# A change to a kernel

A Trainium2 kernel in raw Bass. Each change is traced through the code before it is run; then its result is given, and at the end why.

## The inputs

From the reference program:

~~~python
kernel_name = 'mk_adaln_d2_jaxref_r8_f7e1dc'
~~~

The reference program's inputs, by name, type and shape:

~~~text
L0_attn_hidden_states: float32 [2, 1024, 256]
L0_attn_in_proj_w: float32 [1024, 256]
L0_attn_conv_w: float32 [512, 4]
L0_attn_conv_b: float32 [512]
L0_attn_x_proj_w: float32 [48, 512]
L0_attn_dt_proj_w: float32 [512, 16]
L0_attn_dt_proj_b: float32 [512]
L0_attn_A_log: float32 [512, 16]
L0_attn_D: float32 [512]
L0_attn_out_proj_w: float32 [256, 512]
L0_ffn_router_w: float32 [8, 256]
L0_ffn_gate_w: float32 [8, 688, 256]
L0_ffn_up_w: float32 [8, 688, 256]
L0_ffn_down_w: float32 [8, 256, 688]
L0_c: float32 [2, 256]
L0_wmod: float32 [256, 1536]
L1_attn_Wq: float32 [3, 256, 256]
L1_attn_Wk: float32 [3, 256, 256]
L1_attn_Wv: float32 [3, 256, 256]
L1_attn_fc_w: float32 [256, 256]
L1_attn_fc_b: float32 [256]
L1_ffn_norm1_w: float32 [256]
L1_ffn_norm2_w: float32 [256]
L1_ffn_wq: float32 [256, 2048]
L1_ffn_wk: float32 [256, 512]
L1_ffn_wv: float32 [256, 512]
L1_ffn_wo: float32 [2048, 256]
L1_ffn_gate_w: float32 [256, 8]
L1_ffn_w1: float32 [8, 256, 512]
L1_ffn_w3: float32 [8, 256, 512]
L1_ffn_w2: float32 [8, 512, 256]
L1_c: float32 [2, 256]
L1_wmod: float32 [256, 1536]
~~~

## The kernel

This version passes the check below. Parts that the changes do not touch are left out, as marked.

~~~python
from contextlib import ExitStack, contextmanager
import numpy as np
import concourse.bass as bass
from concourse import mybir
P = 128
F32 = mybir.dt.float32
BF16 = mybir.dt.bfloat16
F32R = mybir.dt.float32r
I32 = mybir.dt.int32
U32 = mybir.dt.uint32
ALU = mybir.AluOpType
ACT = mybir.ActivationFunctionType
AX_X = mybir.AxisListType.X
B, L, D = 2, 1024, 256
NT = B * L // P
TB = L // P
KC = D // P
EPS = 1e-5
DI, NS, DTR, DC = 512, 16, 16, 4
CD = DI // P
EXP = 8
# ... lines 22 to 28 left out
        self.eng, self.sem, self.base, self.n = eng, sem, 0, 0
# ... lines 30 to 49 left out
def flat(ap):
    return ap.rearrange("p a b -> p (a b)")
def dve_rstd(dve, own, src, nrm, g, turn, rms, landed=None):
    st, mean, var, sd, rstd, t = nrm
    for j in range(NT):
        if landed is not None and j % 4 == 0:
            dve.wait_ge(landed[j // 4], 16)
        own.mark(dve.bn_stats(st[:, j, :], src[:, j, :]))
    own.wait()
    own(dve.tensor_tensor(mean[:, :], st[:, :, 1], st[:, :, 4], ALU.add))
    own(dve.tensor_tensor(t[:, :], st[:, :, 1], st[:, :, 4], ALU.subtract))
    own(dve.scalar_tensor_tensor(t[:, :], t[:, :], 0.25, t[:, :], ALU.mult, ALU.mult))
    own(dve.tensor_tensor(var[:, :], st[:, :, 2], st[:, :, 5], ALU.add))
    own(dve.scalar_tensor_tensor(var[:, :], var[:, :], 1.0 / D, t[:, :], ALU.mult, ALU.add))
    own(dve.tensor_scalar(mean[:, :], mean[:, :], 0.5, None, ALU.mult))
    if rms:
        own(dve.tensor_tensor(t[:, :], mean[:, :], mean[:, :], ALU.mult))
        own(dve.tensor_tensor(var[:, :], var[:, :], t[:, :], ALU.add))
    dve.tensor_scalar(var[:, :], var[:, :], EPS, None, ALU.add).then_inc(g.s_var, 1)
    dve.wait_ge(g.s_sd, g.norms + turn)
    own(dve.reciprocal(rstd[:, :], sd[:, :]))
    own(dve.tensor_tensor(t[:, :], var[:, :], rstd[:, :], ALU.mult))
    own(dve.tensor_tensor(t[:, :], t[:, :], rstd[:, :], ALU.mult))
    own(dve.tensor_scalar(t[:, :], t[:, :], -0.5, 1.5, ALU.mult, ALU.add))
    own(dve.tensor_tensor(rstd[:, :], rstd[:, :], t[:, :], ALU.mult))
def act_sqrt(act, nrm, g, turn):
    st, mean, var, sd, rstd, t = nrm
    act.wait_ge(g.s_var, g.norms + turn)
    act.activation(sd[:, :], var[:, :], ACT.Sqrt).then_inc(g.s_sd, 1)
# ... lines 79 to 86 left out
def modulation(nc, g, c_in, wmod, c_next, wmod_next, hidden, ident_in):
    ctx = ExitStack()
    with ctx:
        sb = lambda n, s, d=F32: ctx.enter_context(nc.sbuf_tensor(f"m_{n}", s, d))
        def sem(n):
            s = ctx.enter_context(nc.semaphore(f"m_{n}"))
            g.spent.append(s)
            return s
# ... lines 95 to 98 left out
        s_mm, s_raw, s_own, s_row, s_rowed, s_fit, s_kept = (sem(n) for n in ("mm", "raw", "own", "row", "rowed", "fit", "kept"))
        mod, ps = g.mod, g.ps
# ... lines 101 to 118 left out
        def _(act):
# ... lines 120 to 123 left out
            for b in range(B):
                act.wait_ge(s_mm, b + 1)
                act.activation(mod[:, b, :], ps[:, 4 * b:4 * b + 3, :].rearrange("p a n -> p (a n)"),
                               ACT.Copy).then_inc(s_raw, 1)
            for n, bank in enumerate((3, 7, 0)):
                act.wait_ge(s_row, n + 1)
                act.activation(later[:, n * 512:(n + 1) * 512], ps[0:B, bank, :], ACT.Copy).then_inc(s_rowed, 1)
# ... lines 131 to 168 left out
def mamba(nc, g, w_in, conv_w, conv_b, xproj, dtw, dtb, a_log, dskip, w_out):
    ctx = ExitStack()
    with ctx:
        sb = lambda n, s, d=F32: ctx.enter_context(nc.sbuf_tensor(f"mb_{n}", s, d))
        x, mod, ps, ident, nrm = g.x, g.mod, g.ps, g.ident, g.nrm
        def sem(n):
            s = ctx.enter_context(nc.semaphore(f"mb_{n}"))
            g.spent.append(s)
            return s
        st, mean, var, sd, rstd, t_unused = nrm
# ... lines 179 to 186 stand in the diff
        xn = [two(dg[:, 0:2, :]), two(dg[:, 4:6, :])]
        hT = [dg[:, 2:4, :], bb[:, 12:14, :]]
        win = bb[:, 14:16, :]
        xa = [[bb[:, 8 + k, :] for k in range(CD)], [dg[:, 12 + k, :] for k in range(CD)]]
        dtv = [[ud[:, 0, 1, :], ud[:, 1, 1, :], bb[:, 6, :], bb[:, 7, :]], [dg[:, 8 + k, :] for k in range(CD)]]
        uv = [[ud[:, 0, 0, :], ud[:, 1, 0, :]] + xa[0][2:], xa[1]]
        low_v = [[bb[:, k, :] for k in range(CD)], [dg[:, 4 + k, :] for k in range(CD)]]
# ... lines 194 to 204 stand in the diff
        dram = lambda n, s: nc.dram_tensor(f"mb_{n}", s, F32, kind="Internal").ap()
        d_u, d_dt, d_xa, d_z, d_g = (dram(n, [BK, P, L]) for n in ("du", "ddt", "dxa", "dz", "dgat"))
        d_b, d_c, d_dg = dram("db_rows", [B, NS, L]), dram("dc_rows", [NS, L]), dram("ddiag", [NS, P, L])
        s_in, s_win, s_own, s_am = sem("in"), sem("win"), sem("own"), sem("am")
# ... lines 209 to 214 stand in the diff
        s_cout = sem("cout")
        s_ctp, s_ct, s_dg, s_dgout = sem("ctp"), sem("ct"), sem("dg"), sem("dgout")
        s_dgfull = [sem(f"dgfull{n}") for n in range(4)]
        s_ud, s_xz, s_gout = [sem("ud0"), sem("ud1")], sem("xz"), sem("gout")
        s_bb, s_dgin = [sem(f"bb{q}") for q in range(NS // 2)], [sem(f"dgin{q}") for q in range(NS // 2)]
        s_da, s_dbx, s_h, s_tp, s_ht, s_y = sem("da"), sem("dbx"), sem("h"), sem("tp"), sem("ht"), sem("y")
        s_skip, s_gated, s_gin, s_op, s_res = sem("skip"), sem("gated"), sem("gin"), sem("op"), sem("res")
        block = ctx.enter_context(nc.Block())
        def pair(i):
            return flat(ps[:, 2 * i:2 * i + 2, :])
        PAIR = {"x": (2, 3, 0, 2, 3, 0, 2, 3), "dt": (1, 0, 1, 0, 3, 1, 0, 2), "z": (3, 1, 0, 2, 3, 1, 0, 2), "narrow": (1, 2)}
# ... lines 226 to 228 left out
        def _(sp):
            sp.dma_start(win, w_in.rearrange("(k p) n -> p k n", p=P)).then_inc(s_win, 16)
            loads = [(cw[:, :, :], conv_w.rearrange("(k p) n -> p k n", p=P)), (cb[:, :], conv_b), (db[:, :], dtb),
                     (dsk[:, :], dskip), (am[:, :, :], a_log.rearrange("(k p) n -> p k n", p=P)),
                     (wx, xproj.rearrange("(k p) n -> p k n", p=P)), (wdt, dtw)]
# ... lines 234 to 238 left out
            def spill_xa(b, k):
                sp.wait_ge(s_xa, b * CD + k + 1)
                sp.dma_start(d_xa[b * CD + k], xa[b][k]).then_inc(s_xaout[b], 16)
# ... lines 242 to 249 stand in the diff
            def place_words(q):
                flat_dg = d_dg.rearrange("n p l -> n (p l)")
                with nc.allow_non_contiguous_dma(reason="only the diagonals"):
                    sp.dma_start(flat_dg[:, q * P:q * P + (P - 1) * (L + 1) + 1:L + 1],
                                 d_c[:, q * P:(q + 1) * P]).then_inc(s_dgout, 16)
            def load_ud(kk):
                sp.wait_ge(s_dbx, (kk - 1) * NS)
                sp.wait_ge(s_da, (kk - 1) * NS)
# ... lines 258 to 262 left out
            def load_xz(kk):
                if kk > 0:
                    sp.wait_ge(s_gated, kk)
                    sp.dma_start(d_g[kk - 1], xz[:, 0, :]).then_inc(s_gout, 16)
                    sp.wait_ge(s_gout, 16 * kk)
                sp.dma_start(xz[:, 0, :], d_xa[kk]).then_inc(s_xz, 16)
                if kk > 0:
                    sp.dma_start(xz[:, 1, :], d_z[kk]).then_inc(s_xz, 16)
            def load_rows(b, q):
                if b > 0:
                    sp.wait_ge(s_dbx, (b * CD - 1) * NS + 2 * q + 2)
                with nc.allow_non_contiguous_dma(reason="one row for all partitions"):
                    sp.dma_start(bb[:, 2 * q:2 * q + 2, :], d_b[b, 2 * q:2 * q + 2, :].rearrange(
                        "(a n) l -> a n l", a=1).to_broadcast([P, 2, L])).then_inc(s_bb[q], 16)
            def load_diag(b, q):
                if b > 0:
                    sp.wait_ge(s_y, (b * CD - 1) * NS + 2 * q + 2)
# ... lines 280 to 291 left out
            for j in range(NS):
                spill_diag(j)
                if j in (4, 7):
                    spill_xa(1, 2 + (j == 7))
                if j == 12:
# ... lines 297 to 302 stand in the diff
            spill_z(1)
            spill_dt(0, 2)
# ... lines 305 to 311 left out
            sp.wait_ge(s_ip, BK + CD)
            for landed in s_dgfull:
                sp.wait_ge(landed, 16 * NS // 4)
# ... lines 315 to 324 left out
            sp.wait_ge(s_sp, BK)
# ... lines 326 to 335 left out
            sp.wait_ge(s_u, BK)
            load_diag(0, 4)
            sp.wait_ge(s_ip, 2 * BK)
# ... lines 339 to 349 left out
            for kk in range(1, BK):
# ... lines 351 to 361 left out
                if kk in (1, 2):
                    if kk == 1:
                        sp.wait_ge(s_cout, 16)
# ... lines 365 to 374 left out
            sp.wait_ge(s_gin, 16 * BK)
        @block.vector
        def _(dve):
# ... lines 378 to 383 left out
            def conv(i):
                k = i % CD
                dve.wait_ge(s_tap, i + 1)
                for tap in range(DC - 1):
                    late = DC - 1 - tap
                    ins = dve.scalar_tensor_tensor(xc[:, i % 2, late:L], pair(PAIR["x"][i])[:, 0:L - late], cw[:, k, tap:tap + 1],
                                                   xc[:, i % 2, late:L], ALU.mult, ALU.add)
                    if tap < DC - 2:
# ... lines 392 to 397 stand in the diff
                dve.scalar_tensor_tensor(low_v[i // CD][i % CD], dtv[i // CD][i % CD], -2.0, pair(PAIR["dt"][i]),
                                         ALU.mult, ALU.add).then_inc(s_low, 1)
            def steps(i):
# ... lines 401 to 405 left out
                dve.tensor_tensor(uv[b][k], dtv[b][k], xa[b][k], ALU.mult).then_inc(s_u, 1)
            normalised(0)
            dve.wait_ge(s_cols, 1)
# ... lines 409 to 416 stand in the diff
            conv(7)
# ... lines 418 to 424 stand in the diff
                steps(i)
            def skip(kk):
                dve.wait_ge(s_y, (kk + 1) * NS)
                dve.wait_ge(s_xz, 32 * kk + 16)
                for half in range(2):
                    cut = slice(half * 512, (half + 1) * 512)
                    dve.scalar_tensor_tensor(xz[:, 0, cut], xz[:, 0, cut], dsk[:, kk % CD:kk % CD + 1], ps[:, 6 + half, :],
                                             ALU.mult, ALU.add).then_inc(s_skip, 1)
            for at in range(NIT):
                kk, n = at // NS, at % NS
# ... lines 435 to 438 left out
                dve.tensor_tensor_scan(h[:, at % 2, :], pair(at % 2), dbx[:, at % 2, :], 0.0, ALU.mult, ALU.add).then_inc(s_h, 1)
                if n == 1 and kk > 0:
                    skip(kk - 1)
            skip(BK - 1)
# ... lines 443 to 460 stand in the diff
                    act.wait_ge(s_tr, 4 * b + q + 1)
                    col = b * 2 * KC + q // 2
# ... lines 463 to 471 left out
            def activated(i):
                act.wait_ge(s_conv, i + 1)
                act.activation(xa[i // CD][i % CD], xc[:, i % 2, :], ACT.Silu).then_inc(s_xa, 1)
# ... lines 475 to 482 left out
            def gate(i):
                act.wait_ge(s_ip, BK + i + 1)
                if i == 0:
                    for landed in s_dgfull:
                        act.wait_ge(landed, 16 * NS // 4)
# ... lines 488 to 491 left out
                act.activation(zr[i], pair(PAIR["z"][i]), ACT.Silu).then_inc(s_z, 1)
# ... lines 493 to 501 left out
            tap(4)
            activated(3)
# ... lines 504 to 512 stand in the diff
            activated(6)
            activated(7)
# ... lines 515 to 520 left out
            for i in range(CD, BK):
                gate(i)
            act.wait_ge(s_am, 2)
            act.wait_ge(s_z, BK)
            def decay(at):
# ... lines 526 to 532 left out
                act.activation(pair(at % 2), ud[:, kk % 2, 1, :], ACT.Exp, scale=am[:, kk % CD, n:n + 1]).then_inc(s_da, 1)
            decay(0)
            decay(1)
            for at in range(NIT):
                for half in range(2):
                    act.wait_ge(s_tp, 2 * at + half + 1)
                    if at >= 2:
                        act.wait_ge(s_y, at - 1)
# ... lines 541 to 546 stand in the diff
            for j in range(NS):
                n = (j + 2) % NS
                if 4 <= j < NS - 2:
                    pool.wait_ge(s_dgfull[j % 4], 16 * (j // 4))
                if j == NS - 2:
                    pool.wait_ge(s_tr, 4)
                pool.tensor_tensor((stage[j % 4] if j < NS - 2 else dg[:, n, :]).rearrange("p (q c) -> p q c", q=TB), over(ident[:, :], TB),
                                   spread(ct[:, n::NS], P), ALU.mult).then_inc(s_dg, 1)
            for at in range(NIT):
# ... lines 556 to 566 left out
                pool.tensor_tensor(dbx[:, at % 2, :], ud[:, kk % 2, 0, :], bb[:, n, :], ALU.mult).then_inc(s_dbx, 1)
                if n == 3 and kk > 0:
# ... lines 569 to 571 left out
                    pool.tensor_tensor(xz[:, 0, :], xz[:, 0, :], xz[:, 1, :], ALU.mult).then_inc(s_gated, 1)
        @block.tensor
        def _(pe):
            def modulated():
                for b in range(B):
                    for q, which in enumerate((CA, SA)):
                        for k in range(KC):
                            n = (b * 2 + q) * KC + k
                            tr = pe.transpose(ps[:, 6 + n // 4, (n % 4) * P:(n % 4 + 1) * P],
                                              mod[:, b, which * D + k * P:which * D + (k + 1) * P], ident[:, :])
                tr.then_inc(s_cols, 1)
            def turned(b):
                pe.wait_ge(s_xn, b + 1)
                for q in range(4):
                    if b > 0:
                        pe.wait_ge(s_hT, 4 + q - 1 if q >= 2 else 4)
                    for j in range(4):
                        tr = pe.transpose(ps[:, q if b == 0 else 2 + q % 2, j * P:(j + 1) * P],
                                          xn[b][:, 4 * (q % 2) + j, (q // 2) * P:(q // 2 + 1) * P], ident[:, :])
                    tr.then_inc(s_tr, 1)
# ... lines 592 to 597 left out
            def inner(i):
                if i >= 3:
                    pe.wait_ge(s_conv, i - 2)
                if i == 0:
                    pe.wait_ge(s_win, 16)
                    pe.wait_ge(s_hT, 4)
                if i == CD:
# ... lines 605 to 610 stand in the diff
                    pe.wait_ge(s_low, CD + i + 1)
                else:
                    pe.wait_ge(s_z, i - CD + 1)
                product(i // CD, CD + i % CD, PAIR["z"][i])
            def narrow(b, k):
                if b == 0 and k == 0:
                    pe.wait_ge(s_in, 16 * 7)
                    pe.wait_ge(s_hT, 8)
                if b == 1 and k == 0:
# ... lines 620 to 639 stand in the diff
                    pe.wait_ge(s_conv, 8)
                elif i in (2, 3):
                    pe.wait_ge(s_low, i - 1)
# ... lines 643 to 650 stand in the diff
            inner(0)
            inner(1)
            inner(2)
# ... lines 654 to 656 left out
            narrow(0, 0)
            narrow(0, 1)
# ... lines 659 to 676 left out
            pe.wait_ge(s_z, BK)
            def turn_state(at):
                pe.wait_ge(s_h, at + 1)
                for half in range(2):
                    if at >= 1:
                        pe.wait_ge(s_ht, 2 * (at - 1) + half + 1)
                    for q in range(4):
                        c = (4 * half + q) * P
                        tr = pe.transpose(ps[:, 4 + half, q * P:(q + 1) * P], h[:, at % 2, c:c + P], ident[:, :])
                    tr.then_inc(s_tp, 1)
            def sum_state(at):
                kk, n = at // NS, at % NS
                if kk == 0 and n == 0:
                    pe.wait_ge(s_dg, NS)
# ... lines 691 to 700 left out
                mm.then_inc(s_y, 1)
# ... lines 702 to 706 left out
            pe.wait_ge(s_gin, 16 * BK)
            pe.wait_ge(s_gated, BK)
            for j in range(NT):
                if j >= 8:
                    pe.wait_ge(s_res, j - 7)
                b = j // TB
                for k in range(CD):
# ... lines 714 to 719 stand in the diff
    def __call__(self, shape, dtype=F32):
        n = 1
        for s in shape:
            n *= s
        words = n // 2 if dtype == BF16 else n
        v = self.ap[:, self.at:self.at + words]
        self.at += words
# ... lines 727 to 731 left out
        return v.rearrange("p (" + " ".join(names) + ") -> p " + " ".join(names), **dict(zip(names[:-1], shape[:-1])))
def spread(ap, n):
    p, d = ap.shape
# ... lines 735 to 741 stand in the diff
    ctx = ExitStack()
    with ctx:
        sb = lambda n, s, d=F32: ctx.enter_context(nc.sbuf_tensor(f"e{layer}_{n}", s, d))
        sem = lambda n: g.moe_sems[n]
        x, mod, ps, ident = g.x, g.mod, g.ps, g.ident
# ... lines 747 to 752 left out
        S = SLOT_TILES
        W = D + EXP
        RING = 4
        NG = NT // 4
        ROWS = B * L
# ... lines 758 to 760 left out
        nrm = g.nrm
# ... lines 762 to 774 left out
        sg, hh, yo = c([F]), c([F]), c([2, D])
# ... lines 776 to 789 left out
        slotf, tilef, inf = sb("slotf", [P, 2 * NT]), sb("tilef", [P, 2 * NT]), sb("inf", [P, 2 * NT])
# ... lines 791 to 796 left out
        warm = sb("warm", [P, 1])
        modT = sb("modT", [P, 4 * KC]) if hs is None else None
# ... lines 799 to 805 stand in the diff
        s_cols, s_modT, s_res = sem("cols"), sem("modT"), sem("res")
        s_tr, s_xT, s_lg, s_lgT, s_bt = sem("tr"), sem("xT"), sem("lg"), sem("lgT"), sem("bt")
        s_exd, s_ex, s_m, s_rank = sem("exd"), sem("ex"), sem("m"), sem("rank")
# ... lines 809 to 815 stand in the diff
        @block.sync
        def _(sp):
            sp.dma_start(cst[:, :], g.d["moec"]).then_inc(s_in, 16)
            sp.dma_start(rw[:, :, :], router.rearrange("(k p) e -> p k e", p=P)).then_inc(s_in, 16)
            if norm_w is not None:
                sp.dma_start(nwb[:, :], norm_w.rearrange("(a n) -> a n", a=1).to_broadcast([P, D])).then_inc(s_in, 16)
            if hs is None:
                sp.dma_start(acc[0:ROWS, :].rearrange("(j p) d -> p j d", p=P), x[:, :, :]).then_inc(s_acc, 16)
# ... lines 824 to 835 left out
            sp.dma_start(rows[0:ROWS, 0:D].rearrange("(j p) d -> p j d", p=P), xn[:, :, 0:D]).then_inc(s_rows, 16)
            sp.wait_ge(s_wt, 1)
            with nc.allow_non_contiguous_dma(reason="8 weights of a token"):
                sp.dma_start(rows[0:ROWS, D:W].rearrange("(j p) d -> p j d", p=P), xn[:, :, D:W]).then_inc(s_rows, 16)
            sp.dma_start(rows[ROWS:ROWS + P, :], xn[:, 0, :]).then_inc(s_rows, 16)
            for e in range(2, EXP):
# ... lines 842 to 844 left out
                if e == 2 and hs is not None:
                    sp.wait_ge(s_res, 1)
                    sp.dma_start(acc[0:ROWS, :].rearrange("(j p) d -> p j d", p=P), x[:, :, :]).then_inc(s_acc, 16)
            sp.wait_ge(s_rows, 16 * 3)
# ... lines 849 to 857 stand in the diff
            pool.wait_ge(s_ids, 1)
            def gather(i):
# ... lines 860 to 864 left out
            for i in range(S):
# ... lines 866 to 869 left out
                pool.wait_ge(s_ys, i + 1)
                if i > 0:
                    pool.wait_ge(s_add, 16 * i)
                pool.indirect_dma_start(acc[:, :], bass.IndirectOffsetOnAxis(ap=ids[:, i:i + 1], axis=0),
# ... lines 874 to 883 stand in the diff
                    act.wait_ge(s_lg, r - 1)
                if hs is None:
                    act.wait_ge(s_modT, 1)
                for k in range(KC):
                    if hs is None:
# ... lines 889 to 894 left out
                if r >= 1:
# ... lines 896 to 898 left out
                    act.activation(lgT[:, (r - 1) % 2, :], ps[0:EXP, 4 + (r - 1) % 2, :], ACT.Copy).then_inc(s_lgT, 1)
            act.wait_ge(s_lg, NG)
            act.wait_ge(s_bt, NG - 2)
            act.activation(lgT[:, (NG - 1) % 2, :], ps[0:EXP, 4 + (NG - 1) % 2, :], ACT.Copy).then_inc(s_lgT, 1)
# ... lines 903 to 907 left out
            act.activation(v[:, 0, :, :], oht[:, :, :], ACT.Copy, scale=p1).then_inc(s_v0, 1)
            for i in range(S):
# ... lines 910 to 912 left out
                act.activation(sg.rearrange("p (a n) -> p a n", a=FB), ps[:, 0:FB, 0:FN], ACT.Silu).then_inc(s_sg, 1)
                act.wait_ge(s_thp, i + 1)
                if i >= 2:
                    act.wait_ge(s_y, i - 1)
# ... lines 917 to 919 left out
                ins.then_inc(s_hts, 1)
        @block.tensor
        def _(pe):
            if hs is None:
                for b in range(B):
                    for q, which in enumerate((CB, SB)):
                        for k in range(KC):
                            n = (b * 2 + q) * KC + k
                            tr = pe.transpose(ps[:, 6 + n // 4, (n % 4) * P:(n % 4 + 1) * P],
                                              mod[:, b, which * D + k * P:which * D + (k + 1) * P], ident[:, :])
                tr.then_inc(s_cols, 1)
            pe.wait_ge(s_in, 16 * NIN)
            def turn(r):
# ... lines 933 to 935 left out
                for k in range(KC):
                    for t in range(4):
                        tr = pe.transpose(ps[:, 2 * (r % 2) + k, t * P:(t + 1) * P],
# ... lines 939 to 947 left out
            def back(r):
# ... lines 949 to 951 left out
                for t in range(4):
                    tr = pe.transpose(ps[:, 6, (4 * r + t) * EXP:(4 * r + t + 1) * EXP], lgT[:, r % 2, t * P:(t + 1) * P],
# ... lines 954 to 975 left out
            def turn_x(i):
# ... lines 977 to 979 left out
                for k in range(KC):
                    tr = pe.transpose(ps[:, 7, k * P:(k + 1) * P], xin[:, i % RING, k * P:(k + 1) * P], ident[:, :])
                tr.then_inc(s_xtp, 1)
# ... lines 983 to 995 left out
            def turn_h(i):
                pe.wait_ge(s_h, i + 1)
                if i > 0:
                    pe.wait_ge(s_hts, i)
                for c, (f0, n) in enumerate(FCH):
                    a, col = (0, c) if c < HALF else (1, c - HALF)
                    tr = pe.transpose(ps[0:n, 4 + a, col * P:(col + 1) * P], hh[:, f0:f0 + n], ident[:, :])
                tr.then_inc(s_thp, 1)
            def down(i, e):
                pe.wait_ge(s_hts, i + 1)
                if i > 0:
                    pe.wait_ge(s_ys, i)
# ... lines 1008 to 1010 left out
                mm.then_inc(s_y, 1)
# ... lines 1012 to 1022 left out
            down(S - 1, e_last)
        @block.vector
        def _(dve):
# ... lines 1026 to 1033 stand in the diff
                    if j == 3:
                        dve.wait_ge(s_cols, 1)
                        dve.tensor_copy(modT[:, :].rearrange("p (a b) -> p a b", b=1),
                                        ps[:, 6:8, :].rearrange("p a (q c) -> p (a q) c", c=P)[:, :, 0:1]).then_inc(s_modT, 1)
            else:
                norm = Norm(dve, own, g, hs)
                norm.spread(1, True)
                dve.wait_ge(s_in, 16 * NIN)
                for j in range(NT):
# ... lines 1043 to 1059 left out
            if hs is not None:
# ... lines 1061 to 1065 left out
                ins.then_inc(s_res, 1)
# ... lines 1067 to 1078 left out
            dve.tensor_tensor(ex[:, :], top[:, 1, :], top[:, 0, :], ALU.subtract).then_inc(s_exd, 1)
# ... lines 1080 to 1173 left out
class Norm:
    def __init__(self, dve, own, g, hs):
        self.dve, self.own, self.g, self.hs = dve, own, g, hs
    def stats(self, src, j0, n):
        for j in range(j0, j0 + n):
            self.own.mark(self.dve.bn_stats(self.g.nrm[0][:, j, :], src[:, j, :]))
    def spread(self, b, rms):
        dve, own = self.dve, self.own
        st, mean, var, sd, rstd, t = self.g.nrm
        c = slice(b * TB, (b + 1) * TB)
        own.wait()
        own(dve.tensor_tensor(mean[:, c], st[:, c, 1], st[:, c, 4], ALU.add))
        own(dve.tensor_tensor(t[:, c], st[:, c, 1], st[:, c, 4], ALU.subtract))
        own(dve.scalar_tensor_tensor(t[:, c], t[:, c], 0.25, t[:, c], ALU.mult, ALU.mult))
        own(dve.tensor_tensor(var[:, c], st[:, c, 2], st[:, c, 5], ALU.add))
        own(dve.scalar_tensor_tensor(var[:, c], var[:, c], 1.0 / D, t[:, c], ALU.mult, ALU.add))
        own(dve.tensor_scalar(mean[:, c], mean[:, c], 0.5, None, ALU.mult))
        if rms:
            own(dve.tensor_tensor(t[:, c], mean[:, c], mean[:, c], ALU.mult))
            own(dve.tensor_tensor(var[:, c], var[:, c], t[:, c], ALU.add))
        dve.tensor_scalar(var[:, c], var[:, c], EPS, None, ALU.add).then_inc(self.g.s_var, 1)
    def inverse(self, b, turn):
        dve, own = self.dve, self.own
        st, mean, var, sd, rstd, t = self.g.nrm
        c = slice(b * TB, (b + 1) * TB)
        dve.wait_ge(self.g.s_sd, self.g.norms + turn)
        own(dve.reciprocal(rstd[:, c], sd[:, c]))
        own(dve.tensor_tensor(t[:, c], var[:, c], rstd[:, c], ALU.mult))
        own(dve.tensor_tensor(t[:, c], t[:, c], rstd[:, c], ALU.mult))
        own(dve.tensor_scalar(t[:, c], t[:, c], -0.5, 1.5, ALU.mult, ALU.add))
        own(dve.tensor_tensor(rstd[:, c], rstd[:, c], t[:, c], ALU.mult))
    def centred(self, dst, x, j0, n):
        mean, rstd = self.g.nrm[1], self.g.nrm[4]
        for j in range(j0, j0 + n):
            self.own.mark(self.dve.tensor_scalar(dst[:, j, :], x[:, j, :], mean[:, j:j + 1], rstd[:, j:j + 1], ALU.subtract, ALU.mult))
    def modulated(self, dst, j0, n, which, op):
        self.own.wait()
        h = dst[:, j0:j0 + n, :]
        ins = self.dve.tensor_tensor(h, h, over(self.g.mod[:, j0 // TB, which * D:(which + 1) * D], n), op)
        self.own(ins)
    def scaled(self, dst, j0, n, nwb):
        rstd = self.g.nrm[4]
        for j in range(n):
            ins = self.dve.scalar_tensor_tensor(dst[:, j, :], self.hs[:, j0 + j, :], rstd[:, j0 + j:j0 + j + 1], nwb, ALU.mult, ALU.mult)
        return ins
def act_root(act, g, b, turn):
    c = slice(b * TB, (b + 1) * TB)
    act.wait_ge(g.s_var, g.norms + turn)
    act.activation(g.nrm[3][:, c], g.nrm[2][:, c], ACT.Sqrt).then_inc(g.s_sd, 1)
# ... lines 1223 to 1226 left out
class Ahead:
    AHEAD = 4
    def __init__(self, ctx, nc, g, hs):
        sb = lambda n, s, d=F32: ctx.enter_context(nc.sbuf_tensor(f"h_{n}", s, d))
        sem = lambda n: ctx.enter_context(nc.semaphore(f"h_{n}"))
        self.hs = hs
# ... lines 1233 to 1238 left out
        at, part = 0, {}
# ... lines 1240 to 1263 left out
def attn1(nc, g, pre, fc_w, fc_b, norm_w, wq, wk, wv):
    ctx = ExitStack()
    with ctx:
        sb = lambda n, s, d=F32: ctx.enter_context(nc.sbuf_tensor(f"a1_{n}", s, d))
        sem = lambda n: ctx.enter_context(nc.semaphore(f"a1_{n}"))
        x, mod, ps, ident, hs = g.x, g.mod, g.ps, g.ident, pre.hs
# ... lines 1270 to 1282 left out
        RING = LAG + 1
# ... lines 1284 to 1341 left out
        def pair(n):
            return flat(ps[:, 2 * (n % 2):2 * (n % 2) + 2, :])
# ... lines 1344 to 1355 left out
        def _(pe):
# ... lines 1357 to 1382 left out
            for t in todo:
# ... lines 1384 to 1388 left out
                if what == "flip":
                    for c in range(TB):
                        if i == 0 and c % 4 == 0:
                            pe.wait_ge(s_xn, 2 * b + c // 4 + 1)
                        tr = pe.transpose(ps[:, o + c // 4, (c % 4) * P:(c % 4 + 1) * P], rows_of(b % 2 if b < B else 1)[:, c, i * P:(i + 1) * P], ident[:, :])
# ... lines 1394 to 1513 left out
        def _(dve):
            own = Own(dve, s_own)
            norm = Norm(dve, own, g, hs)
# ... lines 1517 to 1646 left out
def attn2(nc, g, pre, wq, wk, wv, wo):
    ctx = ExitStack()
    with ctx:
        sb = lambda n, s, d=F32: ctx.enter_context(nc.sbuf_tensor(f"a2_{n}", s, d))
        sem = lambda n: ctx.enter_context(nc.semaphore(f"a2_{n}"))
        x, mod, ps, ident = g.x, g.mod, g.ps, g.ident
        SCALE = 1.0 / float(np.sqrt(HD))
        nrm, hs, nwb, w_s, cos, sin, mask, ident_b = g.nrm, pre.hs, pre.nwb, pre.w_s, pre.cos, pre.sin, pre.mask, pre.ident_b
# ... lines 1655 to 1742 left out
        bank = {t: (4, 5)[r % 2] for t, r in ring_at.items()}
        home, earlier, holds, at = {}, {}, {}, 0
# ... lines 1745 to 1752 left out
        def pair(n, w=L, p=slice(0, P)):
            first = home[unit_at[n]]
            return flat(ps[p, first:first + -(-w // 512), :])[:, 0:w]
# ... lines 1756 to 1785 left out
        def _(dve):
            own = Own(dve, s["own"])
            norm = Norm(dve, own, g, hs)
# ... lines 1789 to 1893 left out
                    dve.tensor_tensor(hs[:, c, :], ps[:, bank[what, u, i, h], 0:D], hs[:, c, :], ALU.add).then_inc(s["hs"], 1)
# ... lines 1895 to 1911 left out
                pool.tensor_tensor(wh[LO][at], w_s[at], wh[HI][at].bitcast(F32), ALU.subtract).then_inc(s["wlow"], 1)
# ... lines 1913 to 1926 left out
        def _(act):
# ... lines 1928 to 1944 left out
            def high(u, i):
# ... lines 1946 to 1987 left out
        def _(pe):
# ... lines 1989 to 2006 left out
            for token in todo:
# ... lines 2008 to 2011 left out
                if what == "flip":
                    if i == 0:
                        pe.wait_ge(s["xn"], 1)
                    for c in range(TB):
                        tr = pe.transpose(ps[:, o + c // 4, (c % 4) * P:(c % 4 + 1) * P],
# ... lines 2017 to 2056 left out
                elif what == "turn":
# ... lines 2058 to 2063 left out
                    for h in range(REP):
                        tr = pe.transpose(ps[:, bank[token], h * P:(h + 1) * P], probs(i, h, j * P, (j + 1) * P), ident[:, :])
# ... lines 2066 to 2089 left out
def program(nc, d, out):
    g = Shared()
    ctx = ExitStack()
    with ctx:
        g.x = ctx.enter_context(nc.sbuf_tensor("x", [P, NT, D], F32))
        g.mod = ctx.enter_context(nc.sbuf_tensor("mod", [P, B, 6 * D], F32))
        g.ident = ctx.enter_context(nc.sbuf_tensor("ident", [P, P], F32))
        g.ps = ctx.enter_context(nc.psum_tensor("ps", [P, 8, 512], F32))
# ... lines 2098 to 2102 left out
        g.norms = 0
        g.nrm = norm_buffers(lambda n, s: ctx.enter_context(nc.sbuf_tensor(n, s, F32)), "n")
# ... lines 2105 to 2109 left out
        acc = moe(nc, g, 0, 688, d["router0"], d["g0"], d["u0"], d["d0"], ahead=head_weights(g, d["q1"], d["k1"], d["v1"]))
        hsctx = ExitStack()
        with hsctx:
            hs = hsctx.enter_context(nc.sbuf_tensor("hs", [P, NT, D], F32))
            prectx = ExitStack()
            with prectx:
                pre = Ahead(prectx, nc, g, hs)
                resume(nc, g, pre, acc)
# ... lines 2118 to 2120 left out
def kernel(**inputs):
    import concourse.bacc as _bacc
    from concourse.bass_utils import run_bass_kernel_spmd as _run
    a = {k: np.asarray(v) for k, v in inputs.items()}
    T = np.ascontiguousarray
# ... lines 2126 to 2137 stand in the diff
    k = np.arange
    row16 = (k(NT) * P).astype(np.float32)
    row16[0] = -1
    wide = lambda v: T(np.broadcast_to(v.reshape(1, -1).astype(np.float32), (P, v.size)))
    freq = np.float32(1.0) / np.power(np.float32(1e6), k(0, HD, 2, dtype=np.float32) / np.float32(HD))
    ang = (k(L, dtype=np.float32)[:, None] * freq[None, :]).T
    host.update({
        "cos": np.concatenate([np.cos(ang), np.cos(ang)], 0).astype(np.float32),
        "sin": np.concatenate([np.sin(ang), -np.sin(ang)], 0).astype(np.float32),
# ... lines 2147 to 2153 left out
        "u0": T(a["L0_ffn_up_w"].transpose(0, 2, 1)), "d0": T(a["L0_ffn_down_w"].transpose(0, 2, 1)),
        "router1": T(a["L1_ffn_gate_w"]), "g1": T(a["L1_ffn_w1"]), "u1": T(a["L1_ffn_w3"]), "d1": T(a["L1_ffn_w2"]),
        "n1": T(a["L1_ffn_norm1_w"]), "n2": T(a["L1_ffn_norm2_w"]),
        "wq": T(a["L1_ffn_wq"]), "wk": T(a["L1_ffn_wk"]), "wv": T(a["L1_ffn_wv"]), "wo": T(a["L1_ffn_wo"]),
        "q1": T(a["L1_attn_Wq"]),
        "k1": T(a["L1_attn_Wk"]),
        "v1": T(a["L1_attn_Wv"]),
        "fcw": T(a["L1_attn_fc_w"].T), "fcb": T(a["L1_attn_fc_b"].reshape(1, D)),
# ... lines 2162 to 2168 stand in the diff
~~~

## The check

Each version is built for the chip and then run in the instruction-level simulator with its race detector on. The run must end, and the outputs must be finite and agree with the reference within bounds. A version can fail by a data race, a semaphore race, a deadlock, NaN or inf, wrong values, a read of memory that it has not written, or a refusal by the build. The simulator fills memory that was never written with NaN and refuses most reads of bytes that still belong to an earlier tile. The race detector takes semaphore waits and drains, with what follows from them, as order. Queue order serves between TensorE's matmuls and transposes, except in the row-tile case below; on another engine it does not order a compute instruction's write after an earlier compute instruction's read, whatever the distance. It also counts as data races, when nothing orders them, two engines on one PSUM bank and 32-partition quadrant, reads included; two matmuls from different row tiles of one tiling mode into one bank and quadrant; and two Pool instructions in which different Q7 cores both read or both write the same 16 partitions, the cores being counted from each operand's start partition. A wait on an engine's compute instruction covers its earlier compute instructions. Most reads of SBUF or PSUM bytes last written under another tensor's name are refused, padding included.

## Change 1, to the kernel above

~~~diff
--- before.py
+++ after.py
@@ -179,8 +179,13 @@
         BK = B * CD
         NIT = BK * NS
         bb, dg = sb("bb", [P, NS, L]), sb("dg", [P, NS, L])
+        with nc.sbuf_tensor("mb_wst", [P, DI], F32R) as wst:
+            pass
         ud = sb("ud", [P, 2, 2, L])
-        xz, h, dbx, hts = sb("xz", [P, 2, L]), sb("h", [P, 2, L]), sb("dbx", [P, 2, L]), sb("hts", [P, 2, L])
+        xz, h, dbx = sb("xz", [P, 2, L]), sb("h", [P, 2, L]), sb("dbx", [P, 2, L])
+        with nc.sbuf_tensor("mb_xdr", [P, B, L], F32R) as xdr:
+            pass
+        hts = sb("hts", [P, 2, L])
         cw, cb, db, dsk = sb("cw", [P, CD, DC]), sb("cb", [P, CD]), sb("db", [P, CD]), sb("dsk", [P, CD])
         am = sb("am", [P, CD, NS])
         two = lambda area: area.rearrange("p a (t d) -> p (a t) d", d=D)
@@ -194,11 +199,11 @@
         stage = [dbx[:, 0, :], dbx[:, 1, :], xz[:, 0, :], xz[:, 1, :]]
         zr = [xz[:, 1, :], xz[:, 0, :], dbx[:, 0, :], dbx[:, 1, :], bb[:, 10, :], bb[:, 11, :], bb[:, 8, :], bb[:, 9, :]]
         words = bb[:, 4, :]
-        wx = words[:, 0:CD * 80].rearrange("p (k n) -> p k n", k=CD)
-        wdt = words[0:DTR, 512:512 + DI]
+        wx = words[:, 0:CD * P].rearrange("p (k n) -> p k n", k=CD)
+        wdt = words[:, 512:512 + DI]
         modT, ct = sb("modT", [P, 4 * KC]), sb("ct", [P, TB * NS])
         xc = h[:, :, :]
-        xd = [hts[0:80, 0, :], hts[0:80, 1, :]]
+        xd = bb[0:64, 5, :]
         gt = [[bb[:, k, :] for k in range(CD)], [bb[:, 4 + k, :] for k in range(CD - 1)] + [xz[:, 0, :]]]
         wout = bb[:, 7, :].rearrange("p (k n) -> p k n", k=CD)
         tmp = h[:, 0, 0:2 * D].rearrange("p (a d) -> p a d", a=2)
@@ -209,6 +214,7 @@
         s_cols, s_modT, s_xn, s_tr, s_hT, s_ip = sem("cols"), sem("modT"), sem("xn"), sem("tr"), sem("hT"), sem("ip")
         s_tap, s_conv, s_xa, s_z = sem("tap"), sem("conv"), sem("xa"), sem("z")
         s_dbl, s_xd = sem("dbl"), sem("xd")
+        s_whigh, s_wlow, s_high, s_xlow = sem("whigh"), sem("wlow"), sem("high"), sem("xlow")
         s_dt, s_low, s_exp, s_log, s_sp, s_u = sem("dt"), sem("low"), sem("exp"), sem("log"), sem("sp"), sem("u")
         s_zout, s_uout = [sem(f"zout{n}") for n in range(CD)], [sem("uout0"), sem("uout1")]
         s_xaout, s_dtout, s_bout = [sem("xaout0"), sem("xaout1")], [sem("dtout0"), sem("dtout1")], sem("bout")
@@ -242,8 +248,8 @@
             def spill_rows(b):
                 sp.wait_ge(s_xd, b + 1)
                 if b == 1:
-                    sp.dma_start(d_c, xd[b][32:48, :]).then_inc(s_cout, 16)
-                sp.dma_start(d_b[b], xd[b][64:80, :]).then_inc(s_bout, 16)
+                    sp.dma_start(d_c, xd[32:48, :]).then_inc(s_cout, 16)
+                sp.dma_start(d_b[b], xd[16:32, :]).then_inc(s_bout, 16)
             def spill_diag(j):
                 sp.wait_ge(s_dg, j + 1)
                 sp.dma_start(d_dg[(j + 2) % NS], stage[j % 4] if j < NS - 2 else dg[:, j + 2 - NS, :]).then_inc(s_dgfull[j % 4], 16)
@@ -297,6 +303,7 @@
                     spill_rows(1)
             sp.wait_ge(s_bout, 16 * B)
             sp.wait_ge(s_low, BK)
+            sp.wait_ge(s_cout, 16)
             load_rows(0, 2)
             sp.wait_ge(s_sp, 2)
             load_rows(0, 0)
@@ -392,6 +399,11 @@
                         own(ins)
                     else:
                         ins.then_inc(s_conv, 1)
+            def low_rows(b):
+                dve.wait_ge(s_high, b + 1)
+                at = 2 * PAIR["narrow"][b]
+                dve.tensor_tensor(xdr[96:96 + DTR, b, :], flat(ps[96:96 + DTR, at:at + 2, :]), xdr[96:96 + DTR, b, :].bitcast(F32),
+                                  ALU.subtract).then_inc(s_xlow, 1)
             def relu(i):
                 dve.wait_ge(s_dt, i + 1)
                 own(dve.tensor_scalar(dtv[i // CD][i % CD], pair(PAIR["dt"][i]), db[:, i % CD:i % CD + 1], 0.0, ALU.add, ALU.max))
@@ -409,8 +421,13 @@
             dve.tensor_copy(modT[:, :].rearrange("p (a b) -> p a b", b=1),
                             ps[:, 6:8, :].rearrange("p a (q c) -> p (a q) c", c=P)[:, :, 0:1]).then_inc(s_modT, 1)
             normalised(1)
-            for i in range(6):
+            dve.wait_ge(s_whigh, 1)
+            dve.tensor_tensor(wst[64:64 + DTR, :], wdt[64:64 + DTR, :], wst[64:64 + DTR, :].bitcast(F32), ALU.subtract).then_inc(s_wlow, 1)
+            for i in range(5):
                 conv(i)
+            dve.wait_ge(s_xd, 1)
+            low_rows(0)
+            conv(5)
             relu(0)
             conv(6)
             relu(1)
@@ -418,7 +435,11 @@
             relu(2)
             relu(3)
             dve.wait_ge(s_dbl, 2)
-            dve.tensor_copy(xd[1], flat(ps[0:80, 2 * PAIR["narrow"][1]:2 * PAIR["narrow"][1] + 2, :])).then_inc(s_xd, 1)
+            dve.tensor_copy(xdr[:, 1, :], pair(PAIR["narrow"][1])).then_inc(s_high, 1)
+            low_rows(1)
+            dve.wait_ge(s_bout, 16)
+            dve.wait_ge(s_ct, 1)
+            dve.tensor_copy(xd, flat(ps[0:64, 2 * PAIR["narrow"][1]:2 * PAIR["narrow"][1] + 2, :])).then_inc(s_xd, 1)
             for i in range(CD, BK):
                 relu(i)
             for i in range(BK):
@@ -443,18 +464,28 @@
             dve.wait_ge(s_skip, 2 * BK)
             dve.tensor_tensor(xz[:, 0, :], xz[:, 0, :], xz[:, 1, :], ALU.mult).then_inc(s_gated, 1)
             dve.wait_ge(s_tp, 2 * NIT)
+            norm = Norm(dve, own, g, x)
             for j in range(NT):
                 dve.wait_ge(s_op, j + 1)
                 if j >= 2:
                     dve.wait_ge(s_res, j - 1)
                 own(dve.tensor_tensor(tmp[:, j % 2, :], ps[:, j % 8, 0:D], mod[:, j // TB, GA * D:(GA + 1) * D], ALU.mult))
                 dve.tensor_tensor(x[:, j, :], x[:, j, :], tmp[:, j % 2, :], ALU.add).then_inc(s_res, 1)
+                if j > 0:
+                    dve.wait_ge(s_res, j)
+                    if j < NT - 1:
+                        norm.stats(x, j - 1, 1)
+                if j == TB:
+                    norm.spread(0, False)
+                if j == TB + 3:
+                    norm.inverse(0, 1)
         @block.scalar
         def _(act):
             act.wait_ge(s_in, 16 * 7)
             act.activation(am[:, :, :], am[:, :, :], ACT.Exp).then_inc(s_am, 1)
             act.wait_ge(s_am, 1)
             act.activation(am[:, :, :], am[:, :, :], ACT.Copy, scale=-1.0).then_inc(s_am, 1)
+            act.activation(wst[:, :], wdt, ACT.Copy).then_inc(s_whigh, 1)
             act.wait_ge(s_modT, 1)
             def rows_of(b):
                 for q in range(4):
@@ -504,9 +535,10 @@
             tap(5)
             activated(4)
             act.wait_ge(s_dbl, 1)
-            act.activation(xd[0], flat(ps[0:80, 2 * PAIR["narrow"][0]:2 * PAIR["narrow"][0] + 2, :]), ACT.Copy).then_inc(s_xd, 1)
+            act.activation(xdr[:, 0, :], pair(PAIR["narrow"][0]), ACT.Copy).then_inc(s_high, 1)
+            act.activation(xd, flat(ps[0:64, 2 * PAIR["narrow"][0]:2 * PAIR["narrow"][0] + 2, :]), ACT.Copy).then_inc(s_xd, 1)
             act.wait_ge(s_ctp, 1)
-            act.activation(ct[:, :], ps[:, 2, 0:TB * NS], ACT.Copy).then_inc(s_ct, 1)
+            act.activation(ct[:, :], ps[:, 4, 0:TB * NS], ACT.Copy).then_inc(s_ct, 1)
             tap(6)
             activated(5)
             tap(7)
@@ -541,6 +573,7 @@
                     act.activation(hts[:, at % 2, half * 512:(half + 1) * 512], ps[:, 4 + half, :], ACT.Copy).then_inc(s_ht, 1)
                 if at + 2 < NIT:
                     decay(at + 2)
+            act_root(act, g, 0, 1)
         @block.gpsimd
         def _(pool):
             pool.wait_ge(s_ct, 1)
@@ -605,6 +638,8 @@
                     pe.wait_ge(s_hT, 8)
                 if i == 1:
                     pe.wait_ge(s_modT, 1)
+                if i == 6:
+                    pe.wait_ge(s_ct, 1)
                 product(i // CD, i % CD, PAIR["x"][i])
             def gated(i):
                 if i < CD:
@@ -620,20 +655,24 @@
                     pe.wait_ge(s_conv, 7)
                 pe.wait_ge(s_xa, b * CD + k + 1)
                 for t in range(2):
-                    mm = pe.matmul(ps[0:80, 2 * PAIR["narrow"][b] + t, :], wx[:, k, :], xa[b][k][:, t * 512:(t + 1) * 512],
+                    mm = pe.matmul(ps[:, 2 * PAIR["narrow"][b] + t, :], wx[:, k, :], xa[b][k][:, t * 512:(t + 1) * 512],
                                    start=(k == 0), stop=(k == CD - 1))
                 if k == CD - 1:
                     mm.then_inc(s_dbl, 1)
             def columns():
                 pe.wait_ge(s_xd, 1)
+                pe.wait_ge(s_conv, CD)
                 for q in range(TB):
-                    tr = pe.transpose(ps[:, 2, q * NS:(q + 1) * NS], xd[0][32:48, q * P:(q + 1) * P], ident[32:48, 32:48])
+                    tr = pe.transpose(ps[:, 4, q * NS:(q + 1) * NS], xd[32:48, q * P:(q + 1) * P], ident[32:48, 32:48])
                 tr.then_inc(s_ctp, 1)
             def steps(i):
                 b, k = i // CD, i % CD
-                pe.wait_ge(s_xd, b + 1)
+                pe.wait_ge(s_xlow, b + 1)
+                if i == BK - 1:
+                    pe.wait_ge(s_xd, B)
                 if i == 0:
                     pe.wait_ge(s_ct, 1)
+                    pe.wait_ge(s_wlow, 1)
                 if i == 1:
                     pe.wait_ge(s_conv, 6)
                 elif i == CD:
@@ -643,8 +682,8 @@
                 elif i in (5, 6):
                     pe.wait_ge(s_low, i - 2)
                 for t in range(2):
-                    mm = pe.matmul(ps[:, 2 * PAIR["dt"][i] + t, :], wdt[:, k * P:(k + 1) * P],
-                                   xd[b][0:DTR, t * 512:(t + 1) * 512], start=True, stop=True)
+                    mm = pe.matmul(ps[:, 2 * PAIR["dt"][i] + t, :], wst[:, k * P:(k + 1) * P],
+                                   xdr[:, b, t * 512:(t + 1) * 512], start=True, stop=True)
                 mm.then_inc(s_dt, 1)
             modulated()
             turned(0)
@@ -714,6 +753,7 @@
                     mm = pe.matmul(ps[:, j % 8, 0:D], gt[b][k][:, (j % TB) * P:(j % TB + 1) * P], wout[:, k, :],
                                    start=(k == 0), stop=(k == CD - 1))
                 mm.then_inc(s_op, 1)
+    g.norms += 1
 class Carve:
     def __init__(self, ap):
         self.ap, self.at = ap, 0
@@ -735,7 +775,7 @@
     return ap.rearrange("p (d a) -> p d a", a=1).to_broadcast([p, d, n])
 MOE_SEMS = ("in", "acc", "rows", "pad", "own", "nrm", "xn", "wt", "cols", "modT", "res", "tr", "xT", "lg", "lgT",
             "bt", "exd", "ex", "m", "rank", "oht", "v0", "ohs", "id", "ids", "texp", "xtp", "xts", "ws", "gu",
-            "sg", "h", "thp", "hts", "y", "ys", "end",
+            "sg", "h", "thp", "hts", "y", "ys",
             *(f"w{e}" for e in range(EXP)))
 MOE_CONST = 4 * P + SLOT_TILES + EXP + 2 * NT + 2
 def moe(nc, g, layer, F, router, gate_w, up_w, down_w, hs=None, norm_w=None, out=None, ahead=()):
@@ -799,7 +839,7 @@
         nwb = sb("nwb", [P, D]) if norm_w is not None else None
         res = scr.rearrange("p (a b) -> p a b", a=NT)
         rows = nc.dram_tensor(f"e{layer}_rows", [ROWS + P, W], F32, kind="Internal").ap()
-        acc = nc.dram_tensor(f"e{layer}_acc", [ROWS + P, D], F32, kind="Internal").ap()
+        acc = out if out is not None else nc.dram_tensor(f"e{layer}_acc", [ROWS + P, D], F32, kind="Internal").ap()
         s_in, s_acc, s_rows, s_pad = sem("in"), sem("acc"), sem("rows"), sem("pad")
         s_w = [sem(f"w{e}") for e in range(EXP)]
         s_own, s_nrm, s_xn, s_wt = sem("own"), sem("nrm"), sem("xn"), sem("wt")
@@ -809,7 +849,7 @@
         s_oht, s_v0, s_ohs, s_id, s_ids, s_texp = sem("oht"), sem("v0"), sem("ohs"), sem("id"), sem("ids"), sem("texp")
         *s_xin, s_add = g.pool_sems[layer]
         s_xtp, s_xts, s_ws, s_gu, s_sg, s_h = sem("xtp"), sem("xts"), sem("ws"), sem("gu"), sem("sg"), sem("h")
-        s_thp, s_hts, s_y, s_ys, s_end = sem("thp"), sem("hts"), sem("y"), sem("ys"), sem("end")
+        s_thp, s_hts, s_y, s_ys = sem("thp"), sem("hts"), sem("y"), sem("ys")
         block = ctx.enter_context(nc.Block())
         NIN = 2 + (norm_w is not None)
         WPER = 16 * (3 + (FULL < NF))
@@ -849,9 +889,6 @@
             for dst, src, landed in ahead:
                 sp.dma_start(dst, src).then_inc(landed, 16)
             sp.wait_ge(s_add, 16 * S)
-            if out is not None:
-                sp.dma_start(out, acc[0:ROWS, :]).then_inc(s_end, 16)
-                sp.wait_ge(s_end, 16)
         @block.gpsimd
         def _(pool):
             pool.wait_ge(s_rows, 16 * 3)
@@ -874,10 +911,7 @@
                                         yo[:, i % 2, :], None, compute_op=ALU.add).then_inc(s_add, 16)
         @block.scalar
         def _(act):
-            if hs is None:
-                act_sqrt(act, nrm, g, 1)
-            else:
-                act_root(act, g, 1, 1)
+            act_root(act, g, 1, 1)
             for r in range(NG):
                 act.wait_ge(s_tr, r + 1)
                 if r >= 2:
@@ -1026,8 +1060,12 @@
             own = Own(dve, s_own)
             st, mean, var, sd, rstd, t = nrm
             if hs is None:
-                dve_rstd(dve, own, x, nrm, g, 1, False)
+                norm = Norm(dve, own, g, x)
                 for j in range(NT):
+                    if j == TB:
+                        norm.stats(x, NT - 2, 2)
+                        norm.spread(1, False)
+                        norm.inverse(1, 1)
                     ins = dve.tensor_scalar(xn[:, j, 0:D], x[:, j, :], mean[:, j:j + 1], rstd[:, j:j + 1], ALU.subtract, ALU.mult)
                     if j % 4 == 3:
                         ins.then_inc(s_nrm, 1)
@@ -2126,12 +2164,14 @@
     chunked = lambda v: T(v.reshape(CD, P).T)
     xp = a["L0_attn_x_proj_w"]
     pad16 = np.zeros((16, DI), np.float32)
+    dtw = a["L0_attn_dt_proj_w"].T
     host = {
         "hidden": T(a["L0_attn_hidden_states"].reshape(B * L, D)),
         "ident": np.eye(P, dtype=np.float32),
         "c0": T(a["L0_c"]), "wmod0": T(a["L0_wmod"]), "c1": T(a["L1_c"]), "wmod1": T(a["L1_wmod"]),
         "w_in": T(a["L0_attn_in_proj_w"].T), "conv_w": T(a["L0_attn_conv_w"]), "conv_b": chunked(a["L0_attn_conv_b"]),
-        "xproj": T(np.concatenate([xp[:DTR], pad16, xp[DTR + NS:], pad16, xp[DTR:DTR + NS]], 0).T), "dtw": T(a["L0_attn_dt_proj_w"].T),
+        "xproj": T(np.concatenate([xp[:DTR], xp[DTR:DTR + NS], xp[DTR + NS:], pad16, xp[:DTR], pad16, xp[:DTR], pad16], 0).T),
+        "dtw": T(np.concatenate([dtw, pad16, pad16, pad16, dtw, pad16, dtw, pad16], 0)),
         "dtb": chunked(a["L0_attn_dt_proj_b"]), "a_log": T(a["L0_attn_A_log"]), "dskip": chunked(a["L0_attn_D"]),
         "w_out": T(a["L0_attn_out_proj_w"].T),
     }
@@ -2162,7 +2202,7 @@
     })
     nc = _bacc.Bacc("TRN2", target_bir_lowering=False, num_devices=1)
     d = {k: nc.dram_tensor(f"in_{k}", v.shape, mybir.dt.from_np(v.dtype), kind="ExternalInput").ap() for k, v in host.items()}
-    out = nc.dram_tensor("out_x", (B * L, D), F32, kind="ExternalOutput").ap()
+    out = nc.dram_tensor("out_x", (B * L + P, D), F32, kind="ExternalOutput").ap()
     program(nc, d, out)
     r = _run(nc, [{f"in_{k}": v for k, v in host.items()}], core_ids=[0])
-    return r.results[0]["out_x"].reshape(B, L, D)
+    return r.results[0]["out_x"][:B * L].reshape(B, L, D)
~~~

### Trace

1. Hunks in order.
- Allocation: `wst` [P,512] F32R is entered and left just before `ud`; `xdr` [P,B,L] F32R just before `hts`.
- Views: `wx` 4×128 words, `wdt` 128 rows, `xd = bb[0:64,5,:]`.
- Semaphores s_whigh, s_wlow, s_high, s_xlow.
- SP: `spill_rows` uses rows 32:48 and 16:32; an s_cout wait precedes `load_rows(0, 2)`.
- DVE: `low_rows`, the wst low rows, the b=1 copy split into two copies, layer-norm statistics inside the residual loop.
- ACT: whigh, high copy, `ct` from bank 4, `act_root` at the end.
- PE: inner(6) wait, narrow with M=128, columns into bank 4, steps on wst/xdr.
- `g.norms += 1`; moe takes half-norms; acc becomes `out`; s_end goes.
- Host: xproj and dtw layouts, out_x with P more rows.

2. Space and aliasing. `wst` is released before `ud` is placed, so it shares the first 2 KiB of `ud`, which is ud[:,0,0,0:512] = half of uv[0][0]. `xdr` is 2·1024·4 = 8 KiB, exactly `hts`. SBUF does not grow on this reading. Can uv[0][0] overwrite wst too early? DVE `steps(0)` comes after relu(7), which has waited s_dt 8, that is, all eight PE products. relu(0) writes ud[:,0,1,:], at words 1024 and up, clear of wst. Later reads of ud[:,0,0,:] follow a full 1024-word write under the name ud.

3. xdr against hts. hts is first written by ACT after s_tp, which PE raises in `turn_state`, behind all its `steps` in queue order. The DVE writes of xdr precede s_xlow, on which PE waited. No stale name is read: wst is written in all 128 rows by `act.activation(wst[:, :], wdt, ACT.Copy)` and xdr in all 128 rows by each high copy.

4. Shapes and algebra. xproj has 16·8 = 128 rows, so wx is [128,4,128], 512 words; wdt takes words 512 to 1023. dtw has rows 0-15, 64-79 and 96-111 filled, zeros elsewhere. wst row 64-79 becomes w − high(w), xdr row 96-111 becomes x − high(x). The K=128 sum gives high·high + low(w)·high(x) + high(w)·low(x). B and C rows at 16-47 of xdr meet zero weights and are finite. B in xd[16:32] and C in xd[32:48] match `xp[DTR:DTR+NS]` and `xp[DTR+NS:]`.

5. Loading of wdt. ACT has waited s_in 16*7 and the list holds seven loads. DVE waits s_whigh before reading wdt. `wst[64:80]`, `wdt[64:80]` share quadrant 2; `xdr[96:112]` and the PSUM rows are both at 96. One PSUM input per DVE instruction, so the Trainium skill's two-PSUM-input hazard does not arise. PE steps(0) waits s_wlow.

6. b=0 chain. narrow(0) fills banks 2,3; ACT copies to xdr (s_high 1), then to xd (s_xd 1). DVE waits s_xd 1 and s_high 1 before reading banks 2,3 rows 96-111, so both ACT reads are over. steps(0) writes pair 1, banks 2,3, after s_xlow 1. The DVE wait stands between conv(4) and conv(5): ACT reaches the copies after activated(4), needing s_conv 5 only. No cycle there.

7. columns in bank 4. Earlier occupant is x3 (pair 2): `pe.wait_ge(s_conv, CD)` = 4 covers conv(3), itself behind tap(3)'s s_tap 4. Next occupant x6 waits s_ct 1. Does inner(6) stand behind columns in the PE queue? Those lines (659-676) are left out. ACT already waited s_ctp before tap(6), and tap(6) is the use of x6, which is consistent with columns first; the printed lines cannot settle it. Were it the other way, inner(6) would hang.

8. b=1 chain. narrow(1) fills banks 4,5. DVE copy raises s_high to 2 after having itself seen 1, so the two producers are ordered. low_rows(1) waits 2, raises s_xlow 2. Then DVE waits s_bout 16 (d_b[0] read out of xd) and s_ct (columns read xd) before overwriting xd. Can s_bout 16 come from spill_rows(1)? That waits s_xd 2, which follows. steps(4) to steps(6) use pairs 3, 1, 0; steps(7) uses pair 2 and has `pe.wait_ge(s_xd, B)`, after DVE's last read of banks 4,5.

9. bb[:,5]. `load_rows(0, 2)` writes bb 4 and 5. SP holds s_bout 32, s_low 8 and now s_cout 16, so the DMA readers of xd are finished; the words in bb 4 were last read by narrow, whglobal copies and wlow, all before s_low 8. The printed views put nothing else in bb 5 until gt.

10. Correction to step 9's naming: the readers of bb 4 are narrow (wx), the s_whigh activation and the s_wlow subtraction.

11. Residual loop. At j=1, wait s_res 1 then stats of x[0]; at j=8 stats of 7, then spread(0) over columns 0-7; at j=14 stats of 13; j=15 does none. `own.wait()` opens spread. Rewriting mean after normalised's early reads on DVE: the s_res waits cover earlier DVE instructions. At j=11 inverse(0,1) waits s_sd; ACT's act_root runs after all hts copies, depending only on s_var. No cycle.

12. Counters. mamba waits norms+1, then `g.norms += 1`, and moe waits the following value for one spread; one s_var and one s_sd per half. The increment sits after the block. In moe, j=0..7 use the half finished in mamba; at j=8 stats 14,15, spread(1) and inverse(1,1) fill 8-15, under own waits and the s_sd wait. Statistics 8-13 cross the block boundary, as x itself does in the old reader.

13. moe output. acc = out has ROWS+P rows, matching out_x. The removed waits were for the copy alone; `sp.wait_ge(s_add, 16 * S)` remains, so the final adds have landed. Padding accumulates into the extra rows, which the host slices off. Whether those rows are initialised lies in left-out lines; the same rows existed in the internal acc.

14. Weighing. No printed line gives a fault. Riskiest new access is the xd overwrite by DVE for b=1, closed by `dve.wait_ge(s_bout, 16)` and `dve.wait_ge(s_ct, 1)`; the wst overlay is closed by relu(7)'s s_dt wait. Remaining doubts are the hidden PE order around columns and the padding rows of out_x. The forecast is a pass.

Verdict before the run: it passes the check (chance of passing: 73 in 100).

### Result

The version passed the check. It also gave the right result on a Trainium2 chip.

## Why change 1 passed

A near version failed with a data race:

~~~text
PsumBankConflict: PSUM bank conflict (core 0): DVE READ(ps) and the earlier PE WRITE(ps) both use PSUM bank 2, partitions 96-127, and nothing orders them: the earlier instruction is PE instruction #98 and engine DVE is only synchronized with PE instructions through #90.
Prior Instruction I-2869 :  PE Matmult out=[dt.float32@ps_set+1136:[[4096, 128], [1, 16]]] in=[dt.float32@ident_set+4128:[[128, 16], [1, 16]], dt.float32@mb_bb_set+530304:[[16384, 16], [1, 128]]] start_tensor_calc=True stop_tensor_calc=True is_transpose=True tile_size=(32, 128) tile_position=(32, 0)  update:S[mb_ctp]++1
[cut]
~~~

From that version to this one:

~~~diff
--- before.py
+++ after.py
@@ -539,5 +539,5 @@
             act.activation(xd, flat(ps[0:64, 2 * PAIR["narrow"][0]:2 * PAIR["narrow"][0] + 2, :]), ACT.Copy).then_inc(s_xd, 1)
             act.wait_ge(s_ctp, 1)
-            act.activation(ct[:, :], ps[:, 2, 0:TB * NS], ACT.Copy).then_inc(s_ct, 1)
+            act.activation(ct[:, :], ps[:, 4, 0:TB * NS], ACT.Copy).then_inc(s_ct, 1)
             tap(6)
             activated(5)
@@ -639,4 +639,6 @@
                 if i == 1:
                     pe.wait_ge(s_modT, 1)
+                if i == 6:
+                    pe.wait_ge(s_ct, 1)
                 product(i // CD, i % CD, PAIR["x"][i])
             def gated(i):
@@ -660,10 +662,13 @@
             def columns():
                 pe.wait_ge(s_xd, 1)
+                pe.wait_ge(s_conv, CD)
                 for q in range(TB):
-                    tr = pe.transpose(ps[:, 2, q * NS:(q + 1) * NS], xd[32:48, q * P:(q + 1) * P], ident[32:48, 32:48])
+                    tr = pe.transpose(ps[:, 4, q * NS:(q + 1) * NS], xd[32:48, q * P:(q + 1) * P], ident[32:48, 32:48])
                 tr.then_inc(s_ctp, 1)
             def steps(i):
                 b, k = i // CD, i % CD
                 pe.wait_ge(s_xlow, b + 1)
+                if i == BK - 1:
+                    pe.wait_ge(s_xd, B)
                 if i == 0:
                     pe.wait_ge(s_ct, 1)
~~~

The easy break is the bank that `columns()` writes. For b=0, `narrow` fills banks 2 and 3, and after the change DVE reads them too: `low_rows(0)` takes rows 96-111 once `dve.wait_ge(s_xd, 1)` and s_high are met. `columns()` also starts on `pe.wait_ge(s_xd, 1)`, so nothing orders its transposes against that read.

The near version kept them in `ps[:, 2, ...]`. Its message names a PE transpose at ps+1136, which is 2·512 + 112, the q=7 write in bank 2, raising `mb_ctp`. The DVE reader is likely `low_rows(0)`; its instruction is cut. In the kernel before the change only ACT read that result, and its copy raised s_xd.

Here the transposes go to bank 4. `pe.wait_ge(s_conv, CD)` puts them after conv(3), the reader of x3 in pair 2. The s_ct wait at i == 6 holds x6 back until ACT has read bank 4. `pe.wait_ge(s_xd, B)` keeps steps(7), also pair 2, behind DVE's last read of narrow(1). Dropping one of these waits alone was not run.

The deciding rule is in the message and the Trainium skill's PSUM page: two engines on one bank and quadrant need an order, reads included.

The trace in hindsight. Steps 7 and 8 decided it: x3 released by s_conv 4, x6 held by s_ct, steps(7) held by `pe.wait_ge(s_xd, B)`. Step 6 ordered steps(0) behind `low_rows(0)`, but no step said why `columns()` left bank 2, and step 14 ranked the xd overwrite as riskier. Step 7 rested on left-out lines for `columns()` preceding inner(6); the run ended, so that order does not hang. Step 13 left the initial state of the padding rows to unseen lines; the right result shows they do no harm to the sliced output. Step 2's overlay of wst on ud was "on this reading" of the allocator; the build fitted and no stale read was refused.

To carry over. When a change adds a second engine's read of a PSUM result, check every later writer of that bank and quadrant: a semaphore that the first reader raises without having waited for the new read does not cover the new one. If the writer moves to another bank, check that bank's previous reader and next writer.
